# Start-up load order, first PE waits and warm-up, and placement of the Vector reductions in a pipelined CIN plus MLP kernel

A Trainium2 kernel in raw Bass, reviewed for correctness before it was run.

## The reference

~~~python
import numpy as np
import jax
import jax.numpy as jnp
def _softmax(x, axis=-1):
    return jax.nn.softmax(x, axis=axis)
def _gelu(x):
    return jax.nn.gelu(x, approximate=True)
def _silu(x):
    return jax.nn.silu(x)
def _sigmoid(x):
    return jax.nn.sigmoid(x)
def _layernorm(x, axis=-1, eps=1e-05):
    m = jnp.mean(x, axis=axis, keepdims=True)
    v = jnp.var(x, axis=axis, keepdims=True)
    return (x - m) / jnp.sqrt(v + eps)
def _scatter_add(tgt, idx, src, axis=0):
    return tgt.at[idx].add(src)
def _segment_sum(src, seg, n):
    return jax.ops.segment_sum(src, seg, n)
kernel_name = 'mk_dlrm_tower_d1_rec_r8_53687d'
def setup_inputs(seed: int=0):
    np.random.seed(seed)
    _w = jnp.asarray
    def _rec_inputs():
        import jax
        import jax.numpy as jnp
        _tk = jax.random.key(seed)
        dense_ctx = jax.random.normal(jax.random.fold_in(_tk, 190), (512, 16), jnp.float32)
        ids = jnp.stack([jax.random.randint(jax.random.fold_in(_tk, 200 + f), (512,), 0, v, jnp.int32) for f, v in enumerate([12500, 12500, 1000, 12500, 1000, 125000, 12500, 1250, 1250, 12500, 1250, 125000, 12500, 1000, 1250, 1250, 1250, 12500, 12500, 125000, 125000, 1000, 12500, 12500, 1000, 1000, 1250, 125000, 1250, 1000, 1250, 1250, 1250, 1250, 1000, 125000, 1000, 1000, 125000])], axis=1)
        tbl_0 = 0.05 * jax.random.normal(jax.random.fold_in(_tk, 500 + 0), (12500, 16), jnp.float32)
        tbl_1 = 0.05 * jax.random.normal(jax.random.fold_in(_tk, 500 + 1), (12500, 16), jnp.float32)
        tbl_2 = 0.05 * jax.random.normal(jax.random.fold_in(_tk, 500 + 2), (1000, 16), jnp.float32)
        tbl_3 = 0.05 * jax.random.normal(jax.random.fold_in(_tk, 500 + 3), (12500, 16), jnp.float32)
        tbl_4 = 0.05 * jax.random.normal(jax.random.fold_in(_tk, 500 + 4), (1000, 16), jnp.float32)
        tbl_5 = 0.05 * jax.random.normal(jax.random.fold_in(_tk, 500 + 5), (125000, 16), jnp.float32)
        tbl_6 = 0.05 * jax.random.normal(jax.random.fold_in(_tk, 500 + 6), (12500, 16), jnp.float32)
        tbl_7 = 0.05 * jax.random.normal(jax.random.fold_in(_tk, 500 + 7), (1250, 16), jnp.float32)
        tbl_8 = 0.05 * jax.random.normal(jax.random.fold_in(_tk, 500 + 8), (1250, 16), jnp.float32)
        tbl_9 = 0.05 * jax.random.normal(jax.random.fold_in(_tk, 500 + 9), (12500, 16), jnp.float32)
        tbl_10 = 0.05 * jax.random.normal(jax.random.fold_in(_tk, 500 + 10), (1250, 16), jnp.float32)
        tbl_11 = 0.05 * jax.random.normal(jax.random.fold_in(_tk, 500 + 11), (125000, 16), jnp.float32)
        tbl_12 = 0.05 * jax.random.normal(jax.random.fold_in(_tk, 500 + 12), (12500, 16), jnp.float32)
        tbl_13 = 0.05 * jax.random.normal(jax.random.fold_in(_tk, 500 + 13), (1000, 16), jnp.float32)
        tbl_14 = 0.05 * jax.random.normal(jax.random.fold_in(_tk, 500 + 14), (1250, 16), jnp.float32)
        tbl_15 = 0.05 * jax.random.normal(jax.random.fold_in(_tk, 500 + 15), (1250, 16), jnp.float32)
        tbl_16 = 0.05 * jax.random.normal(jax.random.fold_in(_tk, 500 + 16), (1250, 16), jnp.float32)
        tbl_17 = 0.05 * jax.random.normal(jax.random.fold_in(_tk, 500 + 17), (12500, 16), jnp.float32)
        tbl_18 = 0.05 * jax.random.normal(jax.random.fold_in(_tk, 500 + 18), (12500, 16), jnp.float32)
        tbl_19 = 0.05 * jax.random.normal(jax.random.fold_in(_tk, 500 + 19), (125000, 16), jnp.float32)
        tbl_20 = 0.05 * jax.random.normal(jax.random.fold_in(_tk, 500 + 20), (125000, 16), jnp.float32)
        tbl_21 = 0.05 * jax.random.normal(jax.random.fold_in(_tk, 500 + 21), (1000, 16), jnp.float32)
        tbl_22 = 0.05 * jax.random.normal(jax.random.fold_in(_tk, 500 + 22), (12500, 16), jnp.float32)
        tbl_23 = 0.05 * jax.random.normal(jax.random.fold_in(_tk, 500 + 23), (12500, 16), jnp.float32)
        tbl_24 = 0.05 * jax.random.normal(jax.random.fold_in(_tk, 500 + 24), (1000, 16), jnp.float32)
        tbl_25 = 0.05 * jax.random.normal(jax.random.fold_in(_tk, 500 + 25), (1000, 16), jnp.float32)
        tbl_26 = 0.05 * jax.random.normal(jax.random.fold_in(_tk, 500 + 26), (1250, 16), jnp.float32)
        tbl_27 = 0.05 * jax.random.normal(jax.random.fold_in(_tk, 500 + 27), (125000, 16), jnp.float32)
        tbl_28 = 0.05 * jax.random.normal(jax.random.fold_in(_tk, 500 + 28), (1250, 16), jnp.float32)
        tbl_29 = 0.05 * jax.random.normal(jax.random.fold_in(_tk, 500 + 29), (1000, 16), jnp.float32)
        tbl_30 = 0.05 * jax.random.normal(jax.random.fold_in(_tk, 500 + 30), (1250, 16), jnp.float32)
        tbl_31 = 0.05 * jax.random.normal(jax.random.fold_in(_tk, 500 + 31), (1250, 16), jnp.float32)
        tbl_32 = 0.05 * jax.random.normal(jax.random.fold_in(_tk, 500 + 32), (1250, 16), jnp.float32)
        tbl_33 = 0.05 * jax.random.normal(jax.random.fold_in(_tk, 500 + 33), (1250, 16), jnp.float32)
        tbl_34 = 0.05 * jax.random.normal(jax.random.fold_in(_tk, 500 + 34), (1000, 16), jnp.float32)
        tbl_35 = 0.05 * jax.random.normal(jax.random.fold_in(_tk, 500 + 35), (125000, 16), jnp.float32)
        tbl_36 = 0.05 * jax.random.normal(jax.random.fold_in(_tk, 500 + 36), (1000, 16), jnp.float32)
        tbl_37 = 0.05 * jax.random.normal(jax.random.fold_in(_tk, 500 + 37), (1000, 16), jnp.float32)
        tbl_38 = 0.05 * jax.random.normal(jax.random.fold_in(_tk, 500 + 38), (125000, 16), jnp.float32)
        _rk = jax.random.fold_in(_tk, 7)
        W_top1 = 0.0693375 * jax.random.normal(jax.random.fold_in(_tk, 801), (208, 512), jnp.float32)
        W_top2 = 0.0441942 * jax.random.normal(jax.random.fold_in(_tk, 802), (512, 256), jnp.float32)
        W_top3 = 0.0625 * jax.random.normal(jax.random.fold_in(_tk, 803), (256, 1), jnp.float32)
        b_top1 = jnp.zeros((512,), jnp.float32)
        b_top2 = jnp.zeros((256,), jnp.float32)
        return (dense_ctx, ids, tbl_0, tbl_1, tbl_2, tbl_3, tbl_4, tbl_5, tbl_6, tbl_7, tbl_8, tbl_9, tbl_10, tbl_11, tbl_12, tbl_13, tbl_14, tbl_15, tbl_16, tbl_17, tbl_18, tbl_19, tbl_20, tbl_21, tbl_22, tbl_23, tbl_24, tbl_25, tbl_26, tbl_27, tbl_28, tbl_29, tbl_30, tbl_31, tbl_32, tbl_33, tbl_34, tbl_35, tbl_36, tbl_37, tbl_38, W_top1, b_top1, W_top2, b_top2, W_top3)
    dense_ctx, ids, tbl_0, tbl_1, tbl_2, tbl_3, tbl_4, tbl_5, tbl_6, tbl_7, tbl_8, tbl_9, tbl_10, tbl_11, tbl_12, tbl_13, tbl_14, tbl_15, tbl_16, tbl_17, tbl_18, tbl_19, tbl_20, tbl_21, tbl_22, tbl_23, tbl_24, tbl_25, tbl_26, tbl_27, tbl_28, tbl_29, tbl_30, tbl_31, tbl_32, tbl_33, tbl_34, tbl_35, tbl_36, tbl_37, tbl_38, W_top1, b_top1, W_top2, b_top2, W_top3 = _rec_inputs()
    def _L0_rec_setup():
        import jax, jax.numpy as jnp
        import numpy as np
        key = jax.random.key(seed)
        k1, k2, k3 = jax.random.split(key, 3)
        B, F0, D = (1024, 39, 16)
        L = 128
        hash_x = jax.random.normal(k1, (B, F0, D), dtype=jnp.float32)
        W0 = jax.random.normal(k2, (F0 * F0, L), dtype=jnp.float32) * 0.05
        W1 = jax.random.normal(k3, (F0 * (L // 2), L), dtype=jnp.float32) * 0.05
        return {'hash_x': hash_x, 'W0': W0, 'W1': W1}
    _L0_rec_all = _L0_rec_setup()
    _L0_rec_in = {k: v for k, v in _L0_rec_all.items() if k in ('W0', 'W1')}
    del _L0_rec_all
    return {'dense_ctx': dense_ctx, 'ids': ids, 'tbl_0': tbl_0, 'tbl_1': tbl_1, 'tbl_2': tbl_2, 'tbl_3': tbl_3, 'tbl_4': tbl_4, 'tbl_5': tbl_5, 'tbl_6': tbl_6, 'tbl_7': tbl_7, 'tbl_8': tbl_8, 'tbl_9': tbl_9, 'tbl_10': tbl_10, 'tbl_11': tbl_11, 'tbl_12': tbl_12, 'tbl_13': tbl_13, 'tbl_14': tbl_14, 'tbl_15': tbl_15, 'tbl_16': tbl_16, 'tbl_17': tbl_17, 'tbl_18': tbl_18, 'tbl_19': tbl_19, 'tbl_20': tbl_20, 'tbl_21': tbl_21, 'tbl_22': tbl_22, 'tbl_23': tbl_23, 'tbl_24': tbl_24, 'tbl_25': tbl_25, 'tbl_26': tbl_26, 'tbl_27': tbl_27, 'tbl_28': tbl_28, 'tbl_29': tbl_29, 'tbl_30': tbl_30, 'tbl_31': tbl_31, 'tbl_32': tbl_32, 'tbl_33': tbl_33, 'tbl_34': tbl_34, 'tbl_35': tbl_35, 'tbl_36': tbl_36, 'tbl_37': tbl_37, 'tbl_38': tbl_38, 'W_top1': W_top1, 'b_top1': b_top1, 'W_top2': W_top2, 'b_top2': b_top2, 'W_top3': W_top3, 'L0_rec_W0': _L0_rec_in['W0'], 'L0_rec_W1': _L0_rec_in['W1']}
def reference(dense_ctx, ids, tbl_0, tbl_1, tbl_2, tbl_3, tbl_4, tbl_5, tbl_6, tbl_7, tbl_8, tbl_9, tbl_10, tbl_11, tbl_12, tbl_13, tbl_14, tbl_15, tbl_16, tbl_17, tbl_18, tbl_19, tbl_20, tbl_21, tbl_22, tbl_23, tbl_24, tbl_25, tbl_26, tbl_27, tbl_28, tbl_29, tbl_30, tbl_31, tbl_32, tbl_33, tbl_34, tbl_35, tbl_36, tbl_37, tbl_38, W_top1, b_top1, W_top2, b_top2, W_top3, L0_rec_W0, L0_rec_W1):
    import jax
    import jax.numpy as jnp
    def _L0_rec_ref(hash_x, W0, W1):
        import jax, jax.numpy as jnp
        import numpy as np
        x0 = hash_x
        B, F0, D = x0.shape
        L = W0.shape[1]
        z0 = jnp.einsum('bid,bjd->bdij', x0, x0).reshape(B, D, F0 * F0)
        cur0 = jax.nn.relu(jnp.einsum('bdk,kl->bld', z0, W0))
        next_h, direct0 = jnp.split(cur0, 2, axis=1)
        Fk = next_h.shape[1]
        z1 = jnp.einsum('bid,bjd->bdij', x0, next_h).reshape(B, D, F0 * Fk)
        cur1 = jax.nn.relu(jnp.einsum('bdk,kl->bld', z1, W1))
        result = jnp.concatenate([direct0, cur1], axis=1)
        return jnp.sum(result, axis=-1)
    e = jnp.stack([tbl_0[ids[:, 0]], tbl_1[ids[:, 1]], tbl_2[ids[:, 2]], tbl_3[ids[:, 3]], tbl_4[ids[:, 4]], tbl_5[ids[:, 5]], tbl_6[ids[:, 6]], tbl_7[ids[:, 7]], tbl_8[ids[:, 8]], tbl_9[ids[:, 9]], tbl_10[ids[:, 10]], tbl_11[ids[:, 11]], tbl_12[ids[:, 12]], tbl_13[ids[:, 13]], tbl_14[ids[:, 14]], tbl_15[ids[:, 15]], tbl_16[ids[:, 16]], tbl_17[ids[:, 17]], tbl_18[ids[:, 18]], tbl_19[ids[:, 19]], tbl_20[ids[:, 20]], tbl_21[ids[:, 21]], tbl_22[ids[:, 22]], tbl_23[ids[:, 23]], tbl_24[ids[:, 24]], tbl_25[ids[:, 25]], tbl_26[ids[:, 26]], tbl_27[ids[:, 27]], tbl_28[ids[:, 28]], tbl_29[ids[:, 29]], tbl_30[ids[:, 30]], tbl_31[ids[:, 31]], tbl_32[ids[:, 32]], tbl_33[ids[:, 33]], tbl_34[ids[:, 34]], tbl_35[ids[:, 35]], tbl_36[ids[:, 36]], tbl_37[ids[:, 37]], tbl_38[ids[:, 38]]], axis=1)
    z = _L0_rec_ref(e, L0_rec_W0, L0_rec_W1)
    z = z.reshape(z.shape[0], -1)
    h = jnp.concatenate([z, dense_ctx], axis=1)
    h = jnp.maximum(h @ W_top1 + b_top1, 0.0)
    h = jnp.maximum(h @ W_top2 + b_top2, 0.0)
    y = h @ W_top3
    return y
_drawn_inputs = setup_inputs
def setup_inputs(seed=0):
    import zlib
    import numpy as np
    out = dict(_drawn_inputs(seed))
    spreads = {'b_top1': (0.0, 0.8), 'b_top2': (0.0, 0.457)}
    factors = {'tbl_0': 8.0,
     'tbl_1': 8.0,
     'tbl_2': 8.0,
     'tbl_3': 8.0,
     'tbl_4': 8.0,
     'tbl_5': 8.0,
     'tbl_6': 8.0,
     'tbl_7': 8.0,
     'tbl_8': 8.0,
     'tbl_9': 8.0,
     'tbl_10': 8.0,
     'tbl_11': 8.0,
     'tbl_12': 8.0,
     'tbl_13': 8.0,
     'tbl_14': 8.0,
     'tbl_15': 8.0,
     'tbl_16': 8.0,
     'tbl_17': 8.0,
     'tbl_18': 8.0,
     'tbl_19': 8.0,
     'tbl_20': 8.0,
     'tbl_21': 8.0,
     'tbl_22': 8.0,
     'tbl_23': 8.0,
     'tbl_24': 8.0,
     'tbl_25': 8.0,
     'tbl_26': 8.0,
     'tbl_27': 8.0,
     'tbl_28': 8.0,
     'tbl_29': 8.0,
     'tbl_30': 8.0,
     'tbl_31': 8.0,
     'tbl_32': 8.0,
     'tbl_33': 8.0,
     'tbl_34': 8.0,
     'tbl_35': 8.0,
     'tbl_36': 8.0,
     'tbl_37': 8.0,
     'tbl_38': 8.0,
     'L0_rec_W1': 8.0}
    for name, (base, spread) in spreads.items():
        noise = np.random.default_rng([zlib.crc32(name.encode()), seed]).standard_normal(out[name].shape)
        drawn = base * np.exp(spread * noise) if base else spread * noise
        out[name] = jnp.asarray(drawn.astype(out[name].dtype))
    for name, factor in factors.items():
        out[name] = (out[name] * factor).astype(out[name].dtype)
    return out
~~~

## The kernel before

This version passed the check below.

~~~python
from contextlib import ExitStack
import numpy as np
import concourse.bass as bass
from concourse import mybir
ALU = mybir.AluOpType
ACT = mybir.ActivationFunctionType
AX = mybir.AxisListType
F32 = mybir.dt.float32
F32R = mybir.dt.float32r
I32 = mybir.dt.int32
U32 = mybir.dt.uint32
P = 128
B = 512
F = 39
D = 16
HALF = 64
CB = 32
N = CB * D
CHUNKS = B // CB
DENSE = 16
M1, M2 = 512, 256
STEP = 8
FR = F + 1
QUADS = 4
SLOTS = FR * CB // P
GW = SLOTS * D
T0 = 7
DUOS = [[0, 1], [2, 3], [4, 5], [6]]
ND = len(DUOS)
G = 5
T1 = G * QUADS
SPREAD = [0]
WIDE = [1, 2, 3, 4]
SPREAD_FROM = [0, 14, 16, 37]
WIDE_FROM = [[2, 6], [30, 33], [10, 18], [22, 26]]
WHOLE = 2
VT = (G - 1) * QUADS
VG = G - 1
RING = 3
RING0 = 2
BUFS = 3
def is_v(n):
    return n % G != WHOLE
def v_count(n):
    return n // G * VG + n % G + (n % G < WHOLE)
def slot1(g):
    return QUADS * (VG if g == WHOLE else g - (g > WHOLE))
def rows_of(f):
    return [2 * QUADS * (f - STEP * q) + 2 * q for q in range(QUADS) if 0 <= f - STEP * q < 2 * STEP]
def pairs():
    order = [(f, f) for f in range(F)] + [(i, j) for i in range(F) for j in range(i + 1, F)]
    return [order[P * t:P * t + P] for t in range(T0)]
def build(nc, ids, table, select, w0a, w0b, mix, w1, wt1, bt1, wt2, bt2, wt3, dense, out):
    with ExitStack() as ctx:
        def sb(name, shape, dt=F32):
            return ctx.enter_context(nc.sbuf_tensor(name, shape, dt))
        def ps(name, shape):
            return ctx.enter_context(nc.psum_tensor(name, shape, F32))
        def sem(name):
            return ctx.enter_context(nc.semaphore(name))
        ids_sb = sb("ids_sb", [P, 1 + CHUNKS, SLOTS], I32)
        rows_sb = sb("rows_sb", [P, CHUNKS, SLOTS], U32)
        found = sb("found", [P, BUFS, 3, GW])
        x_rows = nc.dram_tensor("x_rows", (BUFS, 3, FR, N), F32, kind="Internal")
        x_wide = sb("x_wide", [P, len(WIDE), QUADS * N])
        x_parts = sb("x_parts", [P, BUFS, N], F32R)
        select_sb = sb("select_sb", [P, T0 + len(SPREAD), P], F32R)
        w0 = sb("w0", [P, T0, P])
        mix_sb = sb("mix_sb", [P, T0, F])
        w1_sb = sb("w1_sb", [P, T1, P])
        w1_hi = sb("w1_hi", [P, VT, P], F32R)
        w1_lo = sb("w1_lo", [P, VT, P], F32R)
        squares = sb("squares", [P, RING0, 2, N])
        z = sb("z", [P, RING, QUADS, N])
        z_hi = sb("z_hi", [P, RING, QUADS, N], F32R)
        z_lo = sb("z_lo", [P, RING, QUADS, N], F32R)
        staging = z[:, :, :, :].rearrange("p r a n -> p (r a n)")
        select_in = staging[:, 0:(T0 + len(SPREAD)) * P]
        w0b_sb = staging[:, (T0 + len(SPREAD)) * P:(2 * T0 + len(SPREAD)) * P]
        h = sb("h", [P, 2, N])
        direct = sb("direct", [HALF, N])
        cur1 = sb("cur1", [P, N])
        feat_a = sb("feat_a", [P, B])
        feat_b = sb("feat_b", [HALF + DENSE, B])
        wt1a_sb = sb("wt1a_sb", [P, M1])
        wt1b_sb = sb("wt1b_sb", [HALF + DENSE, M1])
        wt2_sb = sb("wt2_sb", [P, M1 // P, M2])
        wt3_sb = sb("wt3_sb", [P, M2 // P])
        bt1_sb = sb("bt1_sb", [P, M1 // P])
        bt2_sb = sb("bt2_sb", [P, M2 // P])
        y_sb = sb("y_sb", [1, B])
        spread = ps("spread", [P, QUADS, N])
        sums = ps("sums", [P, 2, N])
        acc0 = ps("acc0", [P, N])
        acc1 = ps("acc1", [P, N])
        hid1_sb = sb("hid1_sb", [P, M1 // P, B])
        hid1 = [hid1_sb[:, m, :] for m in range(M1 // P)]
        hid2 = [z[:, 2, m, :] for m in range(M2 // P)]
        hid1_acc = [sums[:, 0, :], sums[:, 1, :], acc0[:, :], spread[:, 0, :]]
        hid2_acc = [spread[:, 1 + m, :] for m in range(M2 // P)]
        y_acc = spread[0:1, 3, :]
        early, late = slice(0, B - 2 * CB), slice(B - 2 * CB, B)
        ids_in = sem("ids_in")
        select_in_done = sem("select_in_done")
        w0_in = sem("w0_in")
        mix_in = sem("mix_in")
        w1_in = sem("w1_in")
        mlp_in = sem("mlp_in")
        rows_ready = sem("rows_ready")
        select_ready = sem("select_ready")
        w0_ready = sem("w0_ready")
        mixed = sem("mixed")
        w1_hi_ready = sem("w1_hi_ready")
        w1_lo_ready = sem("w1_lo_ready")
        gathered = [sem(f"gathered_{b}") for b in range(BUFS)]
        found_hi_done = sem("found_hi_done")
        found_lo_done = sem("found_lo_done")
        rows_out = [sem(f"rows_out_{b}") for b in range(BUFS)]
        placed = [sem(f"placed_{b}") for b in range(BUFS)]
        wide_in = [sem(f"wide_in_{i}") for i in range(len(WIDE))]
        summed = sem("summed")
        squared = sem("squared")
        contracted0 = sem("contracted0")
        h_ready = sem("h_ready")
        evicted0 = sem("evicted0")
        reduced0 = sem("reduced0")
        spread_done = sem("spread_done")
        multiplied = sem("multiplied")
        half_multiplied = sem("half_multiplied")
        hi_done = sem("hi_done")
        half_hi_done = sem("half_hi_done")
        lo_done = sem("lo_done")
        contracted1_hi = sem("contracted1_hi")
        contracted1 = sem("contracted1")
        evicted1 = sem("evicted1")
        reduced1 = sem("reduced1")
        hid1_done = sem("hid1_done")
        hid1_relu = sem("hid1_relu")
        hid2_done = sem("hid2_done")
        hid2_relu = sem("hid2_relu")
        y_done = sem("y_done")
        y_ready = sem("y_ready")
        out_done = sem("out_done")
        def uses(c):
            return c // BUFS + 1
        def place(queue, c, half):
            b = c % BUFS
            queue.wait_ge(rows_out[b], 16 * uses(c))
            start = x_rows[b, half, 0, 0:1]
            queue.dma_start(x_parts[half:P:2, b, :].bitcast(F32),
                            bass.AP(start.tensor, start.offset, [[N, 2 * STEP], [STEP * N, QUADS], [1, N]])
                            ).then_inc(placed[b], 16)
        block = ctx.enter_context(nc.Block())
        @block.sync
        def _(sp):
            def lay_out(c):
                b = c % BUFS
                sp.wait_ge(found_lo_done, c + 1)
                start = x_rows[b, 0, 0, 0:1]
                sp.dma_start(bass.AP(start.tensor, start.offset, [[GW, P], [FR * N, 3], [1, GW]]),
                             found[:, b, :, :]).then_inc(rows_out[b], 16)
            def widen(c, i):
                if c:
                    sp.wait_ge(multiplied, G * (c - 1) + WIDE[i] + 1)
                def spread_row(parts, t, f, count):
                    sp.dma_start(x_wide[parts, i, t * N:(t + count) * N],
                                 x_rows[c % BUFS, 2, f:f + count, :].rearrange("f n -> (f n)").unsqueeze(0)
                                 .to_broadcast([parts.stop - parts.start, count * N])).then_inc(wide_in[i], 16)
                middle, outer = WIDE_FROM[i]
                spread_row(slice(32, 96), 0, middle, QUADS)
                if WIDE[i] == WHOLE:
                    spread_row(slice(0, 32), 0, middle, 1)
                    spread_row(slice(0, 32), 1, outer + 1, QUADS - 1)
                else:
                    spread_row(slice(0, 32), 0, outer, QUADS)
                spread_row(slice(96, P), 0, outer, QUADS)
            def bring(c):
                if c >= BUFS:
                    sp.wait_ge(placed[c % BUFS], 32 * uses(c - BUFS))
                    sp.wait_ge(multiplied, G * (c - BUFS + 1))
                lay_out(c)
                if c >= BUFS:
                    sp.wait_ge(spread_done, len(SPREAD) * (c - BUFS + 1))
                    sp.wait_ge(summed, ND * (c - BUFS + 1))
                place(sp, c, 0)
                if c:
                    place(sp, c, 1)
            sp.dma_start(ids_sb[:, :, :], ids).then_inc(ids_in, 16)
            sp.dma_start(w1_sb[:, :, :], w1).then_inc(w1_in, 16)
            for dst, src in ((wt1a_sb[:, :], wt1[HALF:HALF + P, :]),
                             (wt1b_sb[0:HALF, :], wt1[0:HALF, :]),
                             (wt1b_sb[HALF:, :], wt1[HALF + P:, :]),
                             (wt2_sb[:, :, :], wt2), (wt3_sb[:, :], wt3), (bt1_sb[:, :], bt1),
                             (bt2_sb[:, :], bt2), (feat_b[HALF:, :], dense)):
                sp.dma_start(dst, src).then_inc(mlp_in, 16)
            bring(0)
            widen(0, 0)
            widen(0, 1)
            bring(1)
            widen(0, 2)
            widen(0, 3)
            widen(1, 0)
            widen(1, 1)
            bring(2)
            widen(1, 2)
            widen(1, 3)
            for c in range(1, CHUNKS - 1):
                if c + 2 < CHUNKS:
                    bring(c + 2)
                for i in range(len(WIDE)):
                    widen(c + 1, i)
            sp.wait_ge(y_ready, 1)
            sp.dma_start(out, y_sb[:, :]).then_inc(out_done, 16)
            sp.wait_ge(out_done, 16)
        @block.gpsimd
        def _(pool):
            for c in range(CHUNKS):
                b = c % BUFS
                if c < 2:
                    pool.wait_ge(rows_ready, c + 1)
                if c >= BUFS:
                    pool.wait_ge(rows_out[b], 16 * uses(c - BUFS))
                for s in range(SLOTS):
                    pool.indirect_dma_start(
                        out=found[:, b, 2, s * D:s * D + D], out_offset=None, in_=table,
                        in_offset=bass.IndirectOffsetOnAxis(ap=rows_sb[:, c, s:s + 1], axis=0)
                    ).then_inc(gathered[b], 16)
        @block.scalar
        def _(act):
            def split(c):
                b = c % BUFS
                act.wait_ge(gathered[b], 16 * SLOTS * uses(c))
                nc.scalar.activation(found[:, b, 0, :].bitcast(F32R), found[:, b, 2, :],
                                     ACT.Copy).then_inc(found_hi_done, 1)
            def square(q):
                n = len(DUOS[q % ND])
                rows = slice(0, P) if n == 2 else slice(HALF, P)
                act.wait_ge(summed, q + 1)
                if q >= RING0:
                    act.wait_ge(contracted0, q - RING0 + 1)
                nc.scalar.activation(squares[rows, q % RING0, 0:n, :], sums[rows, 0:n, :], ACT.Square).then_inc(squared, 1)
            def evict0(c):
                par = c % 2
                act.wait_ge(contracted0, ND * (c + 1))
                if c >= 2:
                    act.wait_ge(multiplied, G * (c - 1))
                nc.scalar.activation(h[0:HALF, par, :], acc0[0:HALF, :], ACT.Relu, scale=0.5).then_inc(h_ready, 1)
                nc.scalar.activation(h[HALF:P, par, :], acc0[0:HALF, :], ACT.Relu, scale=0.5).then_inc(h_ready, 1)
                if c:
                    act.wait_ge(reduced0, c)
                nc.scalar.activation(direct[:, :], acc0[HALF:P, :], ACT.Relu, scale=0.5).then_inc(evicted0, 1)
            def evict1(c):
                act.wait_ge(contracted1, G * (c + 1))
                if c:
                    act.wait_ge(reduced1, c)
                nc.scalar.activation(cur1[:, :], acc1[:, :], ACT.Relu).then_inc(evicted1, 1)
            def high_part(n):
                act.wait_ge(multiplied, n + 1)
                if n >= RING and is_v(n - RING):
                    act.wait_ge(lo_done, v_count(n - RING))
                    act.wait_ge(contracted1_hi, v_count(n - RING))
                nc.scalar.activation(z_hi[:, n % RING], z[:, n % RING], ACT.Copy).then_inc(hi_done, 1)
            def hid1_act(m, batch):
                if m == 0 and batch == early:
                    act.wait_ge(mlp_in, 16 * 8)
                act.wait_ge(hid1_done, m + 1 + (M1 // P if batch == late else 0))
                nc.scalar.activation(hid1[m][:, batch], hid1_acc[m][:, batch], ACT.Relu,
                                     bias=bt1_sb[:, m:m + 1]).then_inc(hid1_relu, 1)
            def hid2_act(m, batch):
                if m == 0 and batch == early:
                    act.wait_ge(contracted1, G * CHUNKS - 2)
                act.wait_ge(hid2_done, m + 1 + (M2 // P if batch == late else 0))
                nc.scalar.activation(hid2[m][:, batch], hid2_acc[m][:, batch], ACT.Relu,
                                     bias=bt2_sb[:, m:m + 1]).then_inc(hid2_relu, 1)
            act.wait_ge(ids_in, 16)
            act.dma_start(select_in, select).then_inc(select_in_done, 16)
            act.dma_start(w0[:, :, :], w0a).then_inc(w0_in, 16)
            act.dma_start(w0b_sb, w0b).then_inc(w0_in, 16)
            act.dma_start(mix_sb[:, :, :], mix).then_inc(mix_in, 16)
            act.wait_ge(select_in_done, 16)
            nc.scalar.activation(select_sb[:, :, :].rearrange("p t m -> p (t m)"), select_in,
                                 ACT.Copy).then_inc(select_ready, 1)
            act.wait_ge(w1_in, 16)
            nc.scalar.activation(w1_hi[:, :, :], w1_sb[:, 0:VT, :], ACT.Copy).then_inc(w1_hi_ready, 1)
            split(0)
            place(act, 0, 1)
            for d in range(ND):
                square(d)
            split(1)
            evict0(0)
            act.wait_ge(half_multiplied, 1)
            nc.scalar.activation(z_hi[:, 0, 0:2], z[:, 0, 0:2], ACT.Copy).then_inc(half_hi_done, 1)
            act.wait_ge(multiplied, 1)
            nc.scalar.activation(z_hi[:, 0, 2:], z[:, 0, 2:], ACT.Copy).then_inc(hi_done, 1)
            for c in range(CHUNKS):
                for g in range(G):
                    n = G * c + g
                    if g == 0 and c < 2:
                        square(ND * (c + 1))
                    if g == 0 and c:
                        evict1(c - 1)
                    if n == 0:
                        high_part(1)
                    if g == 0 and c < 2:
                        square(ND * (c + 1) + 1)
                    if g < 2 and c + 1 < CHUNKS:
                        square(ND * (c + 1) + 2 + g)
                    if g > 2 and 0 < c < CHUNKS - 2:
                        square(ND * (c + 2) + g - 3)
                    if 0 < n < G * CHUNKS - 1 and is_v(n + 1):
                        high_part(n + 1)
                    if g == 2 and c + 1 < CHUNKS:
                        evict0(c + 1)
                    if g == 1 and c + 2 < CHUNKS:
                        split(c + 2)
                    if c == CHUNKS - 1 and g < M1 // P:
                        hid1_act(g, early)
            for m in range(M2 // P):
                hid2_act(m, early)
            evict1(CHUNKS - 1)
            for m in range(M1 // P):
                hid1_act(m, late)
            for m in range(M2 // P):
                hid2_act(m, late)
            act.wait_ge(y_done, 2)
            nc.scalar.activation(y_sb[:, :], y_acc, ACT.Copy).then_inc(y_ready, 1)
        @block.vector
        def _(dve):
            def split(c):
                b = c % BUFS
                dve.wait_ge(found_hi_done, c + 1)
                nc.vector.tensor_tensor(found[:, b, 1, :].bitcast(F32R), found[:, b, 2, :], found[:, b, 0, :],
                                        ALU.subtract).then_inc(found_lo_done, 1)
            def multiply(n):
                c, g = n // G, n % G
                if g == 0:
                    dve.wait_ge(h_ready, 2 * (c + 1))
                if g in SPREAD:
                    dve.wait_ge(spread_done, len(SPREAD) * c + SPREAD.index(g) + 1)
                    x = spread[:, :, :]
                else:
                    dve.wait_ge(wide_in[WIDE.index(g)], 16 * (4 if g == WHOLE else 3) * (c + 1))
                    x = x_wide[:, WIDE.index(g), :].rearrange("p (t n) -> p t n", n=N)
                if n >= RING and is_v(n - RING):
                    dve.wait_ge(lo_done, v_count(n - RING))
                elif n >= RING:
                    dve.wait_ge(contracted1, n - RING + 1)
                nc.vector.tensor_tensor(z[:, n % RING], x,
                                        h[:, c % 2, :].unsqueeze(1).to_broadcast([P, QUADS, N]),
                                        ALU.mult).then_inc(multiplied, 1)
            def low_part(n):
                dve.wait_ge(hi_done, v_count(n))
                if n >= RING and is_v(n - RING):
                    dve.wait_ge(contracted1, n - RING + 1)
                nc.vector.tensor_tensor(z_lo[:, n % RING], z[:, n % RING], z_hi[:, n % RING],
                                        ALU.subtract).then_inc(lo_done, 1)
            def reduce0(c):
                dve.wait_ge(evicted0, c + 1)
                nc.vector.tensor_reduce(feat_b[0:HALF, c * CB:c * CB + CB],
                                        direct[:, :].rearrange("p (b d) -> p b d", d=D), AX.X,
                                        ALU.add).then_inc(reduced0, 1)
            def reduce1(c):
                dve.wait_ge(evicted1, c + 1)
                nc.vector.tensor_reduce(feat_a[:, c * CB:c * CB + CB],
                                        cur1[:, :].rearrange("p (b d) -> p b d", d=D), AX.X,
                                        ALU.add).then_inc(reduced1, 1)
            dve.wait_ge(ids_in, 16)
            nc.vector.tensor_tensor(rows_sb[:, 0, :], ids_sb[:, 1, :], ids_sb[:, 0, :], ALU.add).then_inc(rows_ready, 1)
            nc.vector.tensor_tensor(rows_sb[:, 1:, :], ids_sb[:, 2:, :],
                                    ids_sb[:, 0:1, :].to_broadcast([P, CHUNKS - 1, SLOTS]),
                                    ALU.add).then_inc(rows_ready, 1)
            dve.wait_ge(w0_in, 32)
            nc.vector.tensor_tensor(w0[:, :, :], w0[:, :, :], w0b_sb.rearrange("p (t m) -> p t m", m=P),
                                    ALU.add).then_inc(w0_ready, 1)
            dve.wait_ge(mixed, 1)
            nc.vector.tensor_copy(w0[0:F, 0, :], acc1[0:F, 0:P]).then_inc(w0_ready, 1)
            split(0)
            dve.wait_ge(w1_hi_ready, 1)
            nc.vector.tensor_tensor(w1_lo[:, :, :], w1_sb[:, 0:VT, :], w1_hi[:, :, :],
                                    ALU.subtract).then_inc(w1_lo_ready, 1)
            dve.wait_ge(select_ready, 1)
            split(1)
            dve.wait_ge(h_ready, 2)
            dve.wait_ge(spread_done, 1)
            nc.vector.tensor_tensor(z[:, 0, 0:2], spread[:, 0:2, :],
                                    h[:, 0, :].unsqueeze(1).to_broadcast([P, 2, N]), ALU.mult).then_inc(half_multiplied, 1)
            nc.vector.tensor_tensor(z[:, 0, 2:], spread[:, 2:, :],
                                    h[:, 0, :].unsqueeze(1).to_broadcast([P, 2, N]), ALU.mult).then_inc(multiplied, 1)
            for c in range(CHUNKS):
                for g in range(G):
                    n = G * c + g
                    if n + 1 < G * CHUNKS:
                        multiply(n + 1)
                    if n == 2:
                        split(2)
                    if is_v(n):
                        low_part(n)
                    if n == 0:
                        reduce0(0)
                    if g == 1 and 0 < c < CHUNKS - 2:
                        split(c + 2)
                    if g == 1 and c:
                        reduce1(c - 1)
                    if g == G - 1 and c + 1 < CHUNKS:
                        reduce0(c + 1)
            reduce1(CHUNKS - 1)
        @block.tensor
        def _(pe):
            def add_up(q):
                c = q // ND
                if q % ND == 0:
                    pe.wait_ge(placed[c % BUFS], 32 * uses(c))
                if q:
                    pe.wait_ge(squared, q)
                for a, t in enumerate(DUOS[q % ND]):
                    last = nc.tensor.matmul(sums[:, a, :], select_sb[:, t, :], x_parts[:, c % BUFS, :],
                                            start=True, stop=True)
                last.then_inc(summed, 1)
            def keep_busy(acc, count):
                for _ in range(count):
                    nc.tensor.matmul(acc[:, :], select_sb[:, 0, :],
                                     select_sb[:, 0:N // P, :].rearrange("p t m -> p (t m)"), start=True, stop=True)
            def contract0(q):
                c, d = q // ND, q % ND
                if d == 0 and c:
                    pe.wait_ge(evicted0, c)
                pe.wait_ge(squared, q + 1)
                rows = slice(0, P) if d < ND - 1 else slice(HALF, P)
                for a, t in enumerate(DUOS[d]):
                    last = nc.tensor.matmul(acc0[:, :], w0[rows, t, :], squares[rows, q % RING0, a, :],
                                            start=(t == 0), stop=(t == T0 - 1))
                last.then_inc(contracted0, 1)
            def spread_out(n):
                c, i = n // G, SPREAD.index(n % G)
                if i:
                    pe.wait_ge(multiplied, G * c + SPREAD[i - 1] + 1)
                elif c:
                    pe.wait_ge(multiplied, G * (c - 1) + SPREAD[-1] + 1)
                for q in range(QUADS):
                    rows = slice(32 * q, 32 * q + 32)
                    last = nc.tensor.matmul(spread[:, q, :], select_sb[rows, T0 + i, :], x_parts[rows, c % BUFS, :],
                                            start=True, stop=True)
                last.then_inc(spread_done, 1)
            def contract1_hi(n):
                c, g, r = n // G, n % G, n % RING
                if g == 0 and c:
                    pe.wait_ge(evicted1, c)
                pe.wait_ge(*((hi_done, v_count(n)) if n else (half_hi_done, 1)))
                for a in range(QUADS):
                    t = slot1(g) + a
                    if n == 0 and a == 2:
                        pe.wait_ge(hi_done, 1)
                    nc.tensor.matmul(acc1[:, :], w1_hi[:, t, :], z_hi[:, r, a, :], start=(t == 0), stop=False)
                    last = nc.tensor.matmul(acc1[:, :], w1_lo[:, t, :], z_hi[:, r, a, :], start=False, stop=False)
                last.then_inc(contracted1_hi, 1)
            def contract1_lo(n):
                g, r = n % G, n % RING
                pe.wait_ge(lo_done, v_count(n))
                for a in range(QUADS):
                    last = nc.tensor.matmul(acc1[:, :], w1_hi[:, slot1(g) + a, :], z_lo[:, r, a, :],
                                            start=False, stop=(g == G - 1 and a == QUADS - 1))
                last.then_inc(contracted1, 1)
            def contract1_whole(n, beside):
                r = n % RING
                pe.wait_ge(multiplied, n + 1)
                nc.tensor.matmul(acc1[:, :], w1_sb[0:HALF, VT, :], z[0:HALF, r, 0, :], start=False, stop=False)
                if beside is not None:
                    contract0(beside)
                for a in range(1, QUADS):
                    last = nc.tensor.matmul(acc1[:, :], w1_sb[:, VT + a, :], z[:, r, a, :],
                                            start=False, stop=False)
                last.then_inc(contracted1, 1)
            def hid1_of(m, batch):
                cols = slice(m * P, m * P + P)
                if m == 0 and batch == early:
                    pe.wait_ge(mlp_in, 16 * 8)
                    pe.wait_ge(reduced0, CHUNKS - 2)
                    pe.wait_ge(reduced1, CHUNKS - 2)
                    pe.wait_ge(squared, ND * CHUNKS)
                if m == 2 and batch == early:
                    pe.wait_ge(evicted0, CHUNKS)
                if m == 3 and batch == early:
                    pe.wait_ge(multiplied, G * (CHUNKS - 1) + SPREAD[-1] + 1)
                if batch == late:
                    pe.wait_ge(hid1_relu, m + 1)
                nc.tensor.matmul(hid1_acc[m][:, batch], wt1b_sb[:, cols], feat_b[:, batch],
                                 start=True, stop=False)
                nc.tensor.matmul(hid1_acc[m][:, batch], wt1a_sb[:, cols], feat_a[:, batch],
                                 start=False, stop=True).then_inc(hid1_done, 1)
            def hid2_of(m, batch):
                if batch == late:
                    pe.wait_ge(hid2_relu, m + 1)
                for k in range(M1 // P):
                    if m == 0:
                        pe.wait_ge(hid1_relu, k + 1 + (M1 // P if batch == late else 0))
                    last = nc.tensor.matmul(hid2_acc[m][:, batch], wt2_sb[:, k, m * P:m * P + P], hid1[k][:, batch],
                                            start=(k == 0), stop=(k == M1 // P - 1))
                last.then_inc(hid2_done, 1)
            def y_of(batch):
                for k in range(M2 // P):
                    pe.wait_ge(hid2_relu, k + 1 + (M2 // P if batch == late else 0))
                    last = nc.tensor.matmul(y_acc[:, batch], wt3_sb[:, k:k + 1], hid2[k][:, batch],
                                            start=(k == 0), stop=(k == M2 // P - 1))
                last.then_inc(y_done, 1)
            pe.wait_ge(w0_ready, 1)
            pe.wait_ge(mix_in, 16)
            for t in range(T0):
                last = nc.tensor.matmul(acc1[0:F, 0:P], mix_sb[:, t, :], w0[:, t, :],
                                        start=(t == 0), stop=(t == T0 - 1))
            last.then_inc(mixed, 1)
            pe.wait_ge(select_ready, 1)
            keep_busy(acc0, 36)
            add_up(0)
            spread_out(0)
            pe.wait_ge(w0_ready, 2)
            for d in range(ND):
                if d + 1 < ND:
                    add_up(d + 1)
                contract0(d)
            keep_busy(acc1, 14)
            pe.wait_ge(w1_in, 16)
            pe.wait_ge(w1_lo_ready, 1)
            add_up(ND)
            contract1_hi(0)
            add_up(ND + 1)
            contract0(ND)
            contract1_lo(0)
            contract1_hi(1)
            add_up(ND + 2)
            contract0(ND + 1)
            contract1_lo(1)
            add_up(ND + 3)
            contract0(ND + 2)
            contract1_whole(2, ND + 3)
            spread_out(G)
            contract1_hi(3)
            contract1_lo(3)
            contract1_hi(4)
            for c in range(1, CHUNKS):
                for g in range(G):
                    n = G * c + g
                    if n == G:
                        add_up(2 * ND)
                    if g == 0:
                        contract1_lo(n - 1)
                    if n == G:
                        add_up(2 * ND + 1)
                        contract0(2 * ND)
                    if (n + 2) % G in SPREAD and n + 2 < G * CHUNKS:
                        spread_out(n + 2)
                    if g < 2 and c + 1 < CHUNKS:
                        add_up(ND * (c + 1) + 2 + g)
                        contract0(ND * (c + 1) + 1 + g)
                    if g > 2 and c + 2 < CHUNKS:
                        add_up(ND * (c + 2) + g - 3)
                    if g == G - 1 and c + 2 < CHUNKS:
                        contract0(ND * (c + 2))
                    if n >= G * (CHUNKS - 1) - 1:
                        m = n - G * (CHUNKS - 1) + 1
                        if m < M1 // P:
                            hid1_of(m, early)
                        else:
                            hid2_of(m - M1 // P, early)
                    if g and is_v(n - 1):
                        contract1_lo(n - 1)
                    if n and is_v(n):
                        contract1_hi(n)
                    elif n:
                        contract1_whole(n, ND * (c + 1) + ND - 1 if c + 1 < CHUNKS else None)
            contract1_lo(G * CHUNKS - 1)
            y_of(early)
            pe.wait_ge(reduced0, CHUNKS)
            pe.wait_ge(reduced1, CHUNKS)
            for m in range(M1 // P):
                hid1_of(m, late)
            for m in range(M2 // P):
                hid2_of(m, late)
            y_of(late)
def layout(inputs):
    ids = np.ascontiguousarray(inputs["ids"]).astype(np.int32)
    tables = [np.ascontiguousarray(inputs[f"tbl_{f}"]) for f in range(F)]
    fields = list(range(F)) + [F - 1]
    starts = np.cumsum([0] + [t.shape[0] for t in tables])[fields].astype(np.int32)
    by_slot = np.zeros((P, 1 + CHUNKS, SLOTS), np.int32)
    by_slot[:, 0] = np.repeat(starts, CB).reshape(P, SLOTS)
    for c in range(CHUNKS):
        by_slot[:, 1 + c] = ids[c * CB:c * CB + CB, fields].T.reshape(P, SLOTS)
    from_w0 = np.asarray(inputs["L0_rec_W0"]).reshape(F, F, P)
    w0a, w0b = np.zeros((2, T0 * P, P), np.float32)
    select = np.zeros((P, T0 + len(SPREAD), P), np.float32)
    mix = np.zeros((T0 * P, F), np.float32)
    for t, tile_pairs in enumerate(pairs()):
        for r, (i, j) in enumerate(tile_pairs, HALF if t == T0 - 1 else 0):
            w0a[t * P + r] = from_w0[i, j]
            if i != j:
                w0b[t * P + r] = from_w0[j, i]
            for f in (i, j):
                row = rows_of(f)[0]
                select[row:row + 2, t, r] = 1.0
                mix[t * P + r, f] = -1.0 if i != j else 2.0
    w1 = np.zeros((P, T1, P), np.float32)
    from_w1 = np.asarray(inputs["L0_rec_W1"]).reshape(F, HALF, P)
    for i, g in enumerate(SPREAD):
        for q in range(QUADS):
            for a in range(2):
                f = SPREAD_FROM[q] + 2 * i + a
                row = [r for r in rows_of(f) if r // 32 == q][0]
                select[row:row + 2, T0 + i, HALF * a:HALF * a + HALF] = 1.0
                w1[HALF * a:HALF * a + HALF, slot1(g) + q] = from_w1[f]
    for i, g in enumerate(WIDE):
        middle, outer = WIDE_FROM[i]
        for k in range(QUADS):
            first = g == WHOLE and k == 0
            for p in range(HALF if first else P):
                f = (middle if first or 32 <= p < 96 else outer) + k
                w1[p, slot1(g) + k] = from_w1[f, p % HALF]
    def by_tile(a):
        return np.ascontiguousarray(a.reshape(T0, P, -1).transpose(1, 0, 2))
    return {
        "ids": by_slot,
        "table": np.concatenate(tables),
        "select": select.reshape(P, (T0 + len(SPREAD)) * P),
        "w0a": by_tile(w0a),
        "w0b": by_tile(w0b).reshape(P, T0 * P),
        "mix": by_tile(mix),
        "w1": w1,
        "wt1": np.asarray(inputs["W_top1"]),
        "bt1": np.ascontiguousarray(np.asarray(inputs["b_top1"]).reshape(M1 // P, P).T),
        "wt2": np.ascontiguousarray(np.asarray(inputs["W_top2"]).reshape(M1 // P, P, M2).transpose(1, 0, 2)),
        "bt2": np.ascontiguousarray(np.asarray(inputs["b_top2"]).reshape(M2 // P, P).T),
        "wt3": np.ascontiguousarray(np.asarray(inputs["W_top3"]).reshape(M2 // P, P).T),
        "dense": np.ascontiguousarray(np.asarray(inputs["dense_ctx"]).T),
    }
def kernel(**inputs):
    import concourse.bacc as bacc
    from concourse.bass_utils import run_bass_kernel_spmd
    nc = bacc.Bacc("TRN2", target_bir_lowering=False, num_devices=1)
    arrays, args = {}, []
    for name, a in layout(inputs).items():
        arrays[f"in_{name}_dram"] = a
        args.append(nc.dram_tensor(f"in_{name}_dram", a.shape, mybir.dt.from_np(a.dtype), kind="ExternalInput").ap())
    args.append(nc.dram_tensor("out_0_dram", (1, B), F32, kind="ExternalOutput").ap())
    build(nc, *args)
    got = run_bass_kernel_spmd(nc, [arrays], core_ids=[0]).results[0]["out_0_dram"]
    return got.reshape(B, 1)
~~~

## The change

The change shortens the start and smooths the steady state without touching the arithmetic. The two halves of `W0` move to the head of the sync queue, and the MLP weights, needed only near the end, load after the first chunks have been laid out. TensorE waits for `select_sb` first, and runs its warm-up matmuls only once the first high split exists, with 21 of them instead of 36. On VectorE the per-chunk reductions move to places where their inputs should already be ready, mostly just before the first multiply of the next chunk.

~~~diff
--- before.py
+++ after.py
@@ -185,15 +185,11 @@
                 place(sp, c, 0)
                 if c:
                     place(sp, c, 1)
             sp.dma_start(ids_sb[:, :, :], ids).then_inc(ids_in, 16)
+            sp.dma_start(w0[:, :, :], w0a).then_inc(w0_in, 16)
+            sp.dma_start(w0b_sb, w0b).then_inc(w0_in, 16)
             sp.dma_start(w1_sb[:, :, :], w1).then_inc(w1_in, 16)
-            for dst, src in ((wt1a_sb[:, :], wt1[HALF:HALF + P, :]),
-                             (wt1b_sb[0:HALF, :], wt1[0:HALF, :]),
-                             (wt1b_sb[HALF:, :], wt1[HALF + P:, :]),
-                             (wt2_sb[:, :, :], wt2), (wt3_sb[:, :], wt3), (bt1_sb[:, :], bt1),
-                             (bt2_sb[:, :], bt2), (feat_b[HALF:, :], dense)):
-                sp.dma_start(dst, src).then_inc(mlp_in, 16)
             bring(0)
             widen(0, 0)
             widen(0, 1)
             bring(1)
@@ -203,8 +199,14 @@
             widen(1, 1)
             bring(2)
             widen(1, 2)
             widen(1, 3)
+            for dst, src in ((wt1a_sb[:, :], wt1[HALF:HALF + P, :]),
+                             (wt1b_sb[0:HALF, :], wt1[0:HALF, :]),
+                             (wt1b_sb[HALF:, :], wt1[HALF + P:, :]),
+                             (wt2_sb[:, :, :], wt2), (wt3_sb[:, :], wt3), (bt1_sb[:, :], bt1),
+                             (bt2_sb[:, :], bt2), (feat_b[HALF:, :], dense)):
+                sp.dma_start(dst, src).then_inc(mlp_in, 16)
             for c in range(1, CHUNKS - 1):
                 if c + 2 < CHUNKS:
                     bring(c + 2)
                 for i in range(len(WIDE)):
@@ -273,10 +275,8 @@
                 nc.scalar.activation(hid2[m][:, batch], hid2_acc[m][:, batch], ACT.Relu,
                                      bias=bt2_sb[:, m:m + 1]).then_inc(hid2_relu, 1)
             act.wait_ge(ids_in, 16)
             act.dma_start(select_in, select).then_inc(select_in_done, 16)
-            act.dma_start(w0[:, :, :], w0a).then_inc(w0_in, 16)
-            act.dma_start(w0b_sb, w0b).then_inc(w0_in, 16)
             act.dma_start(mix_sb[:, :, :], mix).then_inc(mix_in, 16)
             act.wait_ge(select_in_done, 16)
             nc.scalar.activation(select_sb[:, :, :].rearrange("p t m -> p (t m)"), select_in,
                                  ACT.Copy).then_inc(select_ready, 1)
@@ -388,22 +388,24 @@
                                     h[:, 0, :].unsqueeze(1).to_broadcast([P, 2, N]), ALU.mult).then_inc(multiplied, 1)
             for c in range(CHUNKS):
                 for g in range(G):
                     n = G * c + g
+                    if g == G - 1 and 0 < c < CHUNKS - 1:
+                        reduce0(c + 1)
+                        reduce1(c - 1)
                     if n + 1 < G * CHUNKS:
                         multiply(n + 1)
-                    if n == 2:
-                        split(2)
                     if is_v(n):
                         low_part(n)
-                    if n == 0:
+                    if n == 2:
                         reduce0(0)
+                        split(2)
+                    if n == G + 1:
+                        reduce0(1)
                     if g == 1 and 0 < c < CHUNKS - 2:
                         split(c + 2)
-                    if g == 1 and c:
+                    if g == 1 and c == CHUNKS - 1:
                         reduce1(c - 1)
-                    if g == G - 1 and c + 1 < CHUNKS:
-                        reduce0(c + 1)
             reduce1(CHUNKS - 1)
         @block.tensor
         def _(pe):
             def add_up(q):
@@ -501,16 +503,17 @@
                     pe.wait_ge(hid2_relu, k + 1 + (M2 // P if batch == late else 0))
                     last = nc.tensor.matmul(y_acc[:, batch], wt3_sb[:, k:k + 1], hid2[k][:, batch],
                                             start=(k == 0), stop=(k == M2 // P - 1))
                 last.then_inc(y_done, 1)
+            pe.wait_ge(select_ready, 1)
             pe.wait_ge(w0_ready, 1)
             pe.wait_ge(mix_in, 16)
             for t in range(T0):
                 last = nc.tensor.matmul(acc1[0:F, 0:P], mix_sb[:, t, :], w0[:, t, :],
                                         start=(t == 0), stop=(t == T0 - 1))
             last.then_inc(mixed, 1)
-            pe.wait_ge(select_ready, 1)
-            keep_busy(acc0, 36)
+            pe.wait_ge(found_hi_done, 1)
+            keep_busy(acc0, 21)
             add_up(0)
             spread_out(0)
             pe.wait_ge(w0_ready, 2)
             for d in range(ND):
~~~

## The check

The check is the build for the chip, then a run in the instruction-level simulator with its race detector on. The run must end, and the outputs must be finite and agree with the reference within bounds. The ways it can end:

A. it passes
B. a data race: two accesses to the same memory (SBUF, PSUM or DRAM) that nothing orders, a PSUM bank conflict among them
C. a semaphore race: a wait that different increments can meet, or an increment or clear that is not ordered with a wait and can change what the wait sees
D. deadlock or hang: instructions wait on each other for ever, whether the build finds the cycle, the simulator stops, or the run times out
E. NaN or inf turns up in an output or on the way
F. wrong values: finite, but they differ from the reference by more than the check allows
G. a read of memory that was never written or still holds another tile's data, or an access out of bounds
H. the build refuses the kernel: no space, an operand or instruction that the hardware rules do not allow, or a check of the builder such as low-precision accumulation
I. the chip stops the program with an error

## The review, before the run

**VectorE order against ScalarE and TensorE (most risk).**
- `reduce0` now runs for 0 at n=2, for 1 at n=6, and for 2..15 at g=4 of c=1..14. That is 16 calls in order.
- `reduce1` runs for 0..13 at g=4 of c=1..14, for 14 at c=15 g=1, and for 15 after the loop. That is also 16 in order.
- `split` still runs 0, 1, 2, then 3..15.

**Possible cycle at g=4.** `reduce0(c+1)` now precedes `multiply(5c+5)` and waits `evicted0 >= c+2`.
- `evict0(c+1)` sits at ScalarE (c, g=2). It needs `contracted0` 4(c+2), `multiplied` 5c and `reduced0 >= c+1`.
- The last contraction is issued inside `contract1_whole(5c+2, ...)`, which needs `multiplied` 5c+3. VectorE has passed that.
- `reduce0(c)` is one chunk earlier, or at n=6 for c=1.
- `multiply(5c+5)` already needed `h_ready` from the same `evict0`, so only its third activation is newly waited for.

**Delayed early reductions.**
- `evict0(1)` waits `reduced0 >= 1`. `reduce0(0)` at n=2 follows `multiply(3)`, which needs nothing from `evict0(1)`.
- `evict0(2)` follows `high_part(8)`, which needs `multiply(8)` at VectorE n=7. `reduce0(1)` at n=6 comes before it.
- `split(3)` now follows `reduce0(1)`. `evicted0 >= 2` was reached before `multiply(5)` finished waiting, or soon after with no dependence on `split(3)`, so `bring(3)` is not blocked.

**Tail (least trust).** `hid1_of(0, early)` runs at TensorE n=74 and waits `reduced1 >= 14`, before `contract1_lo(73)`. `reduce1(13)` moved from VectorE n=71 to n=74, behind `reduce0(15)`.
- `reduce0(15)` needs `evict0(15)`, which needs `contracted0` 64 from TensorE n=72 and `reduced0` 15 from c=13.
- `reduce1(13)` needs `evict1(13)`, which needs `contracted1` 70 from `contract1_lo(69)` at TensorE n=70, and `reduced1` 13.
- Before these, `low_part(73)` needs `contracted1` 71 (TensorE n=71) and `high_part(73)`, which needs `contracted1_hi` through n=70.
- Nothing asks for TensorE work behind `hid1_of(0, early)`, so there is no cycle.
- `evict1(14)` wants `reduced1 >= 14` and `evict1(15)` wants 15. Both are reached in time.

**Buffers of the reductions.** `direct` and `cur1` keep their two-way handshakes (`evicted0`/`reduced0`, `evicted1`/`reduced1`). The early MLP reads columns 0..447, chunks 0..13, under counts of 14. Later reductions write columns 448 and up. The late pass waits for 16 of each.

**`w0` loads.** Two DMAs add 32 to `w0_in`, and VectorE waits for 32. `w0b_sb` occupies staging columns 1024..1919 and `select_in` 0..1023, so the two queues do not overlap. The first `z` write follows VectorE's waits on `w0_in`, `mixed` and `select_ready`. The `mixed` wait also orders VectorE's own read of `w0b_sb` before that write, since TensorE waited on `w0_ready`.

**MLP loads.** There are eight increments of 16 against waits of 128 in both ScalarE and TensorE, ahead of every use. The last sync wait before them is `multiplied >= 5`, reached without these loads. The dense DMA writes `feat_b` partitions 64..79; `reduce0` writes 0..63.

**TensorE start.** The mix matmuls and `mixed` precede `pe.wait_ge(found_hi_done, 1)`. ScalarE reaches `split(0)` through `select_in_done`, `w1_in` and `gathered[0]`, none of which needs TensorE. `found_hi_done` has a single producer in order. `keep_busy(acc0, 21)` overwrites a bank with no reader yet, and `contract0` restarts it with `start=(t == 0)`.

**Unchanged and safe.** The `z`, `z_hi`, `z_lo`, `spread` and `sums` reuse waits, the `x_rows` and `x_parts` recycling, shapes, dtypes and the hi/lo arithmetic are untouched. There is no new SBUF or PSUM allocation, and every tensor is still written before it is read.

Chances: A 93%, B 2%, C 1%, D 2%, E 0.3%, F 0.7%, G 0.5%, H 0.4%, I 0.1%.
Forecast: A.

## The result

The version passed the check. It also gave the right result on a Trainium2 chip.

## An earlier try

An earlier version of this change failed with a data race:

~~~text
PsumBankConflict: PSUM bank conflict (core 0): Activation READ(acc0) and the earlier DVE READ(acc0) both use PSUM bank 6, partitions 0-31, and nothing orders them: the earlier instruction is DVE instruction #8 and engine Activation is only synchronized with DVE instructions through #5. Two engines may not access one 2048-byte PSUM bank within the same 32-partition quadrant at the same time, reads included and whether or not their bytes overlap (here partitions 0-63 on DVE and 0-63 on Activation): the bank is one single-ported RAM per partition and the hardware does not arbitrate. On trn2 the NEFF runs to completion and NRT reports TRAINIUM_NC_ERROR_TYPE_PSUM_COLLISION (NRT_EXEC_COMPLETED_WITH_ERR, code 1004), a colliding read can return corrupted data and a colliding Activation or DVE write is mostly dropped; measured for every pairing of a PE write, an Activation read or write and a DVE read or write in one block, clean across quadrants and across banks. Order the two with a semaphore wait, or put them on different banks. (neuron-cc's scheduler fences such pairs, in a pass concourse does not run; Tile serializes the accesses to each PSUM bank.)
[cut]
~~~

From that version to this one:

~~~diff
--- before.py
+++ after.py
@@ -247,8 +247,7 @@
                 if c >= 2:
                     act.wait_ge(multiplied, G * (c - 1))
                 nc.scalar.activation(h[0:HALF, par, :], acc0[0:HALF, :], ACT.Relu, scale=0.5).then_inc(h_ready, 1)
-                if c:
-                    nc.scalar.activation(h[HALF:P, par, :], acc0[0:HALF, :], ACT.Relu, scale=0.5).then_inc(h_ready, 1)
+                nc.scalar.activation(h[HALF:P, par, :], acc0[0:HALF, :], ACT.Relu, scale=0.5).then_inc(h_ready, 1)
                 if c:
                     act.wait_ge(reduced0, c)
                 nc.scalar.activation(direct[:, :], acc0[HALF:P, :], ACT.Relu, scale=0.5).then_inc(evicted0, 1)
@@ -381,8 +380,6 @@
                                     ALU.subtract).then_inc(w1_lo_ready, 1)
             dve.wait_ge(select_ready, 1)
             split(1)
-            dve.wait_ge(contracted0, ND)
-            nc.vector.tensor_scalar(h[HALF:P, 0, :], acc0[0:HALF, :], 0.5, 0.0, ALU.mult, ALU.max).then_inc(h_ready, 1)
             dve.wait_ge(h_ready, 2)
             dve.wait_ge(spread_done, 1)
             nc.vector.tensor_tensor(z[:, 0, 0:2], spread[:, 0:2, :],
~~~

## Which parts matter

Each of these was run through the same check:

- the change without its part at lines 189 to 195 (from `sp.dma_start(w1_sb[:, :, :], w1).then_inc(w1_in, 16)`) of the kernel before: deadlocked ("DeadlockException: Deadlock detected! / simulate(): machine quiescent with 9 timeline(s) still parked — deadlock: /   core 0 I-1615: parked on SemWait { wait: SyncWait { sync_type: semaphore, id: 102, ant_name: Some("w0_in"), wait_mode: sem_ge_imm, wait_value: Some(32), wait_reg: None }, receive_overhead_ns: 7 }")
- the change without its part at lines 207 to 207 (from `for c in range(1, CHUNKS - 1):`) of the kernel before: deadlocked ("DeadlockException: Deadlock detected! / simulate(): machine quiescent with 5 timeline(s) still parked — deadlock: /   core 0 I-1550: parked on SemWait { wait: SyncWait { sync_type: semaphore, id: 140, ant_name: Some("contracted1"), wait_mode: sem_ge_imm, wait_value: Some(75), wait_reg: None }, receive_overhead_ns: 4 }")
- the change without its part at lines 277 to 278 (from `act.dma_start(w0[:, :, :], w0a).then_inc(w0_in, 16)`) of the kernel before: failed with a data race ("RaceCondition: Single-core race (core 0) / WRITE(w0) without proper synchronization with prior op WRITE(w0) that updates w0_in to 16, but this WRITE only waited on w0_in >= 0. Both are SDMA packets (numbered per (queue, engine) ring, over the whole run, in the order their producers registered them): prior is packets on HWDGE queue of SP (qSPDynamicHW) engines 0,1,2,3,4,5,6,7,8,9,10,11,12,13,14,15 (#1 on engine 0); current is packets on HWDGE queue of Activation (qActDynamicHW) engines 0,1,2,3,4,5,6,7,8,9,10,11,12,13,14,15 (#1 on engine 0): different DMA ")

## Why

As traced below, the waits still get the increments they need, and no moved instruction stands behind work that waits for it.

**`acc0` bank.** The earlier try read `acc0[0:HALF]` from VectorE with a `tensor_scalar` while ScalarE read the same partitions. Both were ordered after TensorE, but not against each other, and the tool reported a conflict on bank 6 for two reads. This version keeps both `h` activations of `evict0` on ScalarE. VectorE no longer reads `acc0`, and `h_ready` still gets two increments per chunk. TensorE's next group waits on `pe.wait_ge(evicted0, c)`.

**`w0` loads.** `dve.wait_ge(w0_in, 32)` needs exactly one pair of loads.
- Without the part that adds them to the sync queue, the tool printed a waiter on `w0_in` at 32. No other code raises that semaphore any more.
- With the old ScalarE pair kept, two queues wrote `w0` with nothing between them, and the race detector stopped it.

The move is sound only when addition and removal go together.

**MLP loads.** The eight loads now follow `widen(1, 3)`, whose wait is `multiplied` at 5, reached without them. Leaving out the new place gave a waiter on `contracted1` at 75. In code order that is ScalarE's `evict1(14)` at c=15, g=0. The 75th increment is `contract1_lo(74)` at TensorE n=75, behind `hid1_of(0, early)` at n=74, which waits for `mlp_in` at 128. The quoted text does not show TensorE's own wait, so this link is read from the code.

**Early reductions on VectorE.**
- ScalarE's `evict0(1)` (c=0, g=2) waits for `reduced0` at 1, and `high_part(4)` comes after it at g=3.
- VectorE's `low_part(4)`, at n=4, needs `high_part(4)`. `reduce0(0)` at n=2 comes before it.
- Placed after `low_part(4)`, `reduce0(0)` would close a cycle: ScalarE in `evict0(1)` waiting for `reduce0(0)`, VectorE in `low_part(4)` waiting for `high_part(4)` (not run).
- Likewise `reduce0(1)` at n=6 precedes `low_part(9)`, whose `high_part(9)` is behind `evict0(2)`.

**Steady state at g=4.** For c=1..14 both reductions stand before `multiply(5c+5)`.
- `reduce0(c+1)` needs `evict0(c+1)`, at ScalarE (c, g=2). Its `contracted0` count comes from `contract1_whole(5c+2, ...)`, which asks VectorE for a multiply it has already issued and ScalarE for a square issued at g=1, before `evict0(c+1)`.
- `reduce1(c-1)` needs `evict1(c-1)`, at ScalarE (c, g=0), earlier in the same queue.
- The next `evict1(c)` needs `reduced1` at c, given by that very reduction.

**Tail.** At TensorE n=74, `pe.wait_ge(reduced1, CHUNKS - 2)` asks for 14. `reduce1(13)` runs at VectorE n=74, after `reduce0(15)`. The latter needs `contracted0` at 64, raised at TensorE n=72. Before them, `low_part(73)` needs `contracted1` at 71, raised at n=71. Nothing in that chain lies behind `hid1_of(0, early)`.

**TensorE start.** The mix matmuls and `mixed` come before `pe.wait_ge(found_hi_done, 1)`. ScalarE reaches `split(0)` without any TensorE result, so the new wait cannot close a loop. The warm-up count, 21 or 36, writes a bank that has no reader yet.

**Not settled.** No run removed the VectorE moves or the TensorE start changes alone. Their safety rests on the passing whole and on the tracing above. No timing is shown.

## On a chip

The chip run settles the values for one run but shows no timing. The Trainium skill's page "TensorE: Matmul & The Clock Gate" says the PE clock depends on recent activity in a free-running window, so whether 21 warm-up matmuls keep the array warm stays open.

## The review in hindsight

The forecast was right. The deciding step was the tail: "Nothing asks for TensorE work behind `hid1_of(0, early)`, so there is no cycle", backed by counts for `contracted0`, `contracted1` and `reduced1`. The MLP check, "eight increments of 16 against waits of 128", and the `w0_in` count cover the two waits that lost their increments when a part with new loads was left out; the tool printed `w0_in` in one run and `contracted1`, downstream of the MLP wait by the code, in the other.

There is one real gap. For the steady state the review says of `evict0` that "only its third activation is newly waited for". That covers `reduce0(c+1)`, but `reduce1(c-1)` moved later, from g=1 to g=4, and it was traced only for 13. The code closes it: apart from TensorE's wait in the tail, the next taker of `reduced1` is `evict1(c)` at ScalarE (c+1, g=0), and VectorE's work before the reduction asks ScalarE for nothing later than `evict0(c+1)` at (c, g=2).

## What to carry to other kernels

When a load moves between queues, check that the old issue is removed and that each semaphore still gets exactly its awaited count: here a missing load deadlocked and a duplicated one raced. When an evacuation is shared between engines, order every pair that touches one PSUM bank and quadrant, two reads included; the Trainium skill's page "PSUM — Partial Sum Buffer" states this and the earlier try failed on it.
